# A change to a kernel

A Trainium2 kernel in raw Bass. Each change is traced through the code before it is run; then its result is given, and at the end why.

## The inputs

From the reference program:

~~~python
kernel_name = 'mk_adj_preln_d4_adj_r2_c4ac04'
~~~

The reference program's inputs, by name, type and shape:

~~~text
x: float32 [64, 128, 256]
adj: int32 [128, 128]
L0_gnn_Wq: float32 [256, 256]
L0_gnn_bq: float32 [256]
L0_gnn_Wk: float32 [256, 256]
L0_gnn_bk: float32 [256]
L0_gnn_Wv: float32 [256, 256]
L0_gnn_bv: float32 [256]
L0_gnn_Wo: float32 [256, 256]
L0_gnn_bo: float32 [256]
L1_gnn_W: float32 [256, 512]
L1_gnn_b: float32 [256]
L2_gnn_W_heads: float32 [4, 256, 256]
L2_gnn_a_heads: float32 [4, 512]
L2_gnn_W_out: float32 [1024, 256]
L2_gnn_a_out: float32 [512]
L2_gnn_w1: float32 [256, 256]
L2_gnn_b1: float32 [256]
L2_gnn_w2: float32 [256, 256]
L2_gnn_b2: float32 [256]
L2_gnn_ln_gamma: float32 [256]
L2_gnn_ln_beta: float32 [256]
L3_gnn_W: float32 [256, 128]
L3_gnn_a: float32 [2, 128, 1]
~~~

## The kernel

This version passes the check below. Parts that the changes do not touch are left out, as marked.

~~~python
import numpy as np
import concourse.bass as bass
from concourse import mybir
from contextlib import ExitStack
FP32 = mybir.dt.float32
BF16 = mybir.dt.bfloat16
F32R = mybir.dt.float32r
INT32 = mybir.dt.int32
ALU = mybir.AluOpType
ACT = mybir.ActivationFunctionType
AX = mybir.AxisListType
N = 128
D = 256
KC = D // N
G = 2
H0, DH = 8, 32
# ... lines 17 to 26 left out
    def group(self, lag):
        g = self.t - lag
        there = not isinstance(g, int) or 0 <= g < self.groups
        return there, g, (self.phase - lag) % 2
# ... lines 31 to 41 left out
def positive(n):
    return not isinstance(n, int) or n > 0
def build_program(nc, x, adj, L0_gnn_Wq, L0_gnn_bq, L0_gnn_Wk, L0_gnn_bk, L0_gnn_Wv, L0_gnn_bv, L0_gnn_Wo,
# ... lines 45 to 53 left out
    with ctx:
        def sb(name, shape, dt=FP32):
            return ctx.enter_context(nc.sbuf_tensor(name, shape, dt))
        def sem(name):
            return ctx.enter_context(nc.semaphore(name))
        x_all = sb("x_all", [N, B, D])
        wh_f = sb("wh_f", [N, KC, DH])
# ... lines 61 to 64 left out
        ident = consts[:, 0:N]
# ... lines 66 to 68 left out
        ident_bf = sb("ident_bf", [N, N], BF16)
# ... lines 70 to 73 left out
        hide0 = sb("hide0", [N, 4, N], BF16)
# ... lines 75 to 80 left out
        bq_c = sb("bq_c", [N, KC])
# ... lines 82 to 101 left out
        probs = sb("probs", [N, 4, 4, N])
        probsT = sb("probsT", [N, 4, 4, N])
        negtop0 = sb("negtop0", [N, 4, 4])
        sum0 = sb("sum0", [N, 2, 4, 4])
        rsum0 = sb("rsum0", [N, 4, 4])
        rwide0 = sb("rwide0", [N, 4, 4 * DH])
# ... lines 108 to 132 left out
        with ExitStack() as early:
# ... lines 134 to 139 left out
            with ExitStack() as layer0:
                sb_0 = taker(layer0)
                wqT_hi, wqT_lo, wkT_hi, wkT_lo, wvT_hi, wvT_lo = [
# ... lines 143 to 145 left out
                hT_hi = sb_0("hT_hi", [N, KC, G, N], F32R)
                hT_lo = sb_0("hT_lo", [N, KC, G, N], F32R)
                qT = sb_0("qT", [N, KC, G, N])
                kT = sb_0("kT", [N, KC, G, N])
                v1 = sb_0("v1", [N, 2, G, H0, DH])
# ... lines 151 to 167 left out
        bank = [ctx.enter_context(nc.psum_tensor(f"bank{i}", [N, 512], FP32)) for i in range(8)]
        raw = probsT[:, :, :, :].rearrange("p a b n -> p (a b n)").rearrange("p (w c d) -> p w c d", w=4, c=2)
# ... lines 170 to 182 left out
        class Pre:
            def __init__(self, k):
# ... lines 185 to 187 left out
                self.bias = sem(f"bias{k}")
                self.x = sem(f"x_done{k}")
        pre = [Pre(k) for k in range(4)]
        def pre_dve(dve, k, at):
            there, g, p = at.group(-2)
            if not there:
                return
            s = pre[k]
            if k == 0:
                dve.wait_ge(x_loaded[p], (g - p) * 8 + 16)
            for c in range(G):
                last = nc.vector.bn_stats(st[:, p, c, :], x_all[:, bass.ds(g * G + c, 1), :].rearrange("p a d -> p (a d)"))
            last.then_inc(s.stats, 1)
        def stats_written(dve, k, at):
            there, g, p = at.group(-2)
            if there:
                dve.wait_ge(pre[k].stats, g * 2 + 1)
        def moments_dve(k, at):
            there, g, p = at.group(-2)
            if not there:
                return
            s = pre[k]
            for c in range(G):
                last = nc.vector.bn_aggr(mv[:, p, c, :], st[:, p, c, :])
            last.then_inc(s.stats, 1)
        def pre_pool(pool, k, at):
# ... lines 214 to 220 left out
            nc.gpsimd.tensor_tensor(var_eps[:, p, :], mv[:, p, :, 1], eps_tile[:, :], ALU.add).then_inc(s.norm, 1)
# ... lines 222 to 224 left out
            nc.gpsimd.tensor_tensor(mean_rstd[:, p, :], mv[:, p, :, 0], rstd[:, p, :], ALU.mult).then_inc(s.norm, 1)
            pool.wait_ge(s.norm, g * 4 + 3)
            nc.gpsimd.tensor_tensor(shift[:, p, :], mean_rstd[:, p, :], minus_one[:, :], ALU.mult).then_inc(s.norm, 1)
        def pre_act(act, k, at, lag=-1):
            there, g, p = at.group(lag)
            if not there:
                return
            s = pre[k]
            act.wait_ge(s.norm, g * 4 + 4)
            for c in range(G):
                last = nc.scalar.activation(h[:, p, c, :], x_all[:, bass.ds(g * G + c, 1), :].rearrange("p a d -> p (a d)"),
                                            ACT.Relu, bias=shift[:, p, c:c + 1], scale=rstd[:, p, c:c + 1])
            last.then_inc(s.h, 1)
        def x_group(g):
            return x_all[:, bass.ds(g * G, G), :]
        def bias_pool(pool, k, at, row):
            there, g, p = at.group(0)
            if not there:
                return
            pool.wait_ge(pre[k].h, g + 1)
            nc.gpsimd.tensor_tensor(x_group(g), x_group(g), row[:, :, :].broadcast_to([N, G, D]), ALU.add).then_inc(pre[k].bias, 1)
        hT0_hi = sem("hT0_hi")
        hT0_lo = sem("hT0_lo")
        hT0_full = sem("hT0_full")
        q_full = sem("q_full")
        k_full = sem("k_full")
        v_full = sem("v_full")
        q_ready = sem("q_ready")
# ... lines 253 to 258 stand in the diff
        pT0_act = sem("pT0_act")
        pT0_dve = sem("pT0_dve")
        av_full = sem("av_full")
        rsum0_step = sem("rsum0_step")
        rT_full = sem("rT_full")
        rT_ready = sem("rT_ready")
        aT_ready = sem("aT_ready")
        o_full = sem("o_full")
        hd_ready = sem("hd_ready")
        hdT_full = sem("hdT_full")
        w1_lo = sem("w1_lo")
        hdT_ready = [sem("hdT_hi_ready"), sem("hdT_lo_ready")]
        ahT_full = sem("ahT_full")
        ahT_ready = [sem("ahT_hi_ready"), sem("ahT_lo_ready")]
        o1_full = sem("o1_full")
        hT2_full = sem("hT2_full")
# ... lines 275 to 284 left out
        w_hi = sem("w_hi")
        w_lo = sem("w_lo")
# ... lines 287 to 333 left out
        def load(dst, src):
            FIRST_LOADS.append((dst, src))
# ... lines 336 to 339 left out
        for dst, src in ((bq_c, L0_gnn_bq), (bk_c, L0_gnn_bk), (bv_c, L0_gnn_bv), (b1_c, L2_gnn_b1)):
            load(dst[:, :], src)
        load(bo_row[:, 0, :], L0_gnn_bo.partition_broadcast(N))
        def load(dst, src):
            LATER_LOADS.append((dst, src))
        load(raw1[:, :, :], L1_gnn_W.rearrange("(c p) e -> p c e", p=N))
        for dst, src in ((degb_row, L1_gnn_b), (b2_row, L2_gnn_b2),
                         (gamma_row, L2_gnn_ln_gamma), (beta_row, L2_gnn_ln_beta)):
            load(dst[:, 0, :], src.partition_broadcast(N))
# ... lines 349 to 362 left out
        def _(sp):
            for dst, src in FIRST_LOADS:
                sp.dma_start(dst, src).then_inc(loads_done, 16)
            for g in range(2):
                sp.dma_start(x_group(g), x_d[:, g * G:(g + 1) * G, :]).then_inc(x_loaded[g], 16)
            for dst, src in LATER_LOADS:
                sp.dma_start(dst, src).then_inc(later_loads_done, 16)
# ... lines 370 to 378 left out
        def _(pool):
# ... lines 380 to 397 left out
            if PHASES > 2:
                pool.wait_ge(pre[1].x, NG)
                def step2(at):
                    there, g, p = at.group(4)
                    if there:
                        pool.wait_ge(y_step, g * 3 + 3)
                        nc.gpsimd.tensor_tensor(var_y[:, :], mv_y[:, :, 1], eps_tile[:, :], ALU.add).then_inc(y_norm, 1)
# ... lines 405 to 408 left out
                    if there:
                        pool.wait_ge(yn_ready, g + 1)
                        nc.gpsimd.tensor_tensor(y[:, :], y[:, :], gamma_row[:, :, :].broadcast_to([N, G, D]),
                                                ALU.mult).then_inc(yg_ready, 1)
                        pool.wait_ge(yg_ready, g + 1)
                        nc.gpsimd.tensor_tensor(x_group(g), x_group(g), y[:, :], ALU.add).then_inc(pre[2].x, 1)
                run_steps(pool, NG, step2, deepest=4)
            if PHASES > 3:
                pool.wait_ge(pre[2].x, NG)
                run_steps(pool, NG, lambda at: pre_pool(pool, 3, at), 4)
        @block.vector
        def _(dve):
            count = [0]
            def link(ins):
                count[0] += 1
                ins.then_inc(dve_setup, 1)
# ... lines 425 to 430 stand in the diff
                nc.vector.tensor_scalar(hide0[:, i, :], adj_f[:, :], 0.0, HIDE, ALU.is_equal, ALU.mult)
            link(nc.vector.tensor_scalar(edge[:, :], adj_f[:, :], 0.0, 0.0, ALU.not_equal, ALU.add, accum_out=edges[:, :]))
            link(nc.vector.reciprocal(poison[:, :], edges[:, :]))
            link(nc.vector.tensor_scalar(poison[:, :], poison[:, :], 0.0, None, ALU.mult))
            assert count[0] == MASKS_DONE
            for c in range(KC):
                link(nc.vector.tensor_scalar(bv_wide[:, c, :], ones[:, :], bv_c[:, c:c + 1], None, ALU.mult))
            assert count[0] == BV_DONE
            for i, dst in ((1, wkT_hi), (3, woT)):
                dve.wait_ge(weights_T, i + 1)
                nc.vector.tensor_copy(dst[:, :, :], bank[i][:, :].rearrange("p (c o) -> p c o", c=2)).then_inc(weights_dve, 1)
            dve.wait_ge(weights_act, 2)
            dve.wait_ge(weights_dve, 1)
            for i, lo, hi in ((0, wqT_lo, wqT_hi), (1, wkT_lo, wkT_hi), (2, wvT_lo, wvT_hi)):
                nc.vector.tensor_tensor(lo[:, :, :], bank[i][:, :].rearrange("p (c o) -> p c o", c=2), hi[:, :, :].bitcast(FP32),
# ... lines 446 to 451 left out
            link(nc.vector.tensor_tensor(bo_row[:, 0, :], bank[7][:, 0:D], bo_row[:, 0, :], ALU.add))
# ... lines 453 to 462 left out
            def late_part(i):
                if i == 0:
                    dve.wait_ge(later_loads_done, LATER_LOADED)
                    for k in range(4):
                        nc.vector.tensor_scalar(hide2[:, k, :], adj_f[:, :], 0.0, HIDE, ALU.is_le, ALU.mult)
                    late(nc.vector.reduce_sum(deg[:, :], adj_f[:, :], AX.X))
                    late(nc.vector.tensor_scalar(degb_row[:, 0, :], degb_row[:, 0, :], deg[:, :], None, ALU.mult))
                    late(nc.vector.tensor_scalar(neg3[:, :], adj_f[:, :], -1.0, 1.0, ALU.mult, ALU.add))
                    late(nc.vector.tensor_scalar(neg3[:, :], neg3[:, :], NEG, None, ALU.mult))
                if i in (1, 2):
                    s = i - 1
                    for hh in range(H2):
                        late(nc.vector.tensor_tensor(prod4, wh[:, :, hh, :], av[:, hh, s:s + 1, :].broadcast_to([N, KC, D]), ALU.mult))
                        late(nc.vector.reduce_sum(wh_f[:, :, s * H2 + hh], prod4, AX.X))
                if i in (0, 3):
                    s = i // 3
                    for k in (slice(0, H2), slice(H2, H2 * KC)):
                        late(nc.vector.tensor_tensor(prod8, wout[:, k, 0:D], a_out_rows[:, s:s + 1, :].broadcast_to([N, H2, D]), ALU.mult))
                        late(nc.vector.reduce_sum(wout[:, k, D + s], prod8, AX.X))
                if i == 3:
                    for s in range(2):
                        late(nc.vector.tensor_tensor(prod3, w3[:, :, 0:F3], a3_rows[:, s:s + 1, :].broadcast_to([N, KC, F3]), ALU.mult))
                        late(nc.vector.reduce_sum(w3[:, :, F3 + s], prod3, AX.X))
            def step0(at):
                f, g, p = at.group(0)
                b, gb, pb = at.group(1)
                z, gz, _ = at.group(2)
                def probs_T(r):
# ... lines 491 to 497 stand in the diff
                    nc.vector.tensor_tensor(x_group(gz), bank[2][:, :].rearrange("p (c d) -> p c d", c=G), x_group(gz),
                                            ALU.add).then_inc(pre[0].x, 1)
                if f:
                    dve.wait_ge(k_full, g + 1)
                    if positive(g):
                        dve.wait_ge(s0_full, g * 4)
                    for c in range(KC):
                        last = nc.vector.tensor_scalar(kT[:, c], bank[0][:, c * 256:(c + 1) * 256].rearrange("p (c n) -> p c n", c=G),
                                                       bk_c[:, c:c + 1], None, ALU.add)
# ... lines 507 to 554 stand in the diff
            assert late_count[0] == LATE_DONE
            def step1(at):
                pre_dve(dve, 1, at)
                f, g, p = at.group(0)
                b, gb, pb = at.group(1)
                stats_written(dve, 1, at)
                if f:
                    for ready, hi, lo, b0 in ((hdT_ready, hdT_hi, hdT_lo, 0), (ahT_ready, ahT_hi, ahT_lo, 2)):
                        dve.wait_ge(ready[0], g + 1)
                        nc.vector.tensor_tensor(lo[:, p], bank[b0 + p][:, :].rearrange("p (k c n) -> p k c n", k=KC, c=G),
                                                hi[:, p].bitcast(FP32), ALU.subtract).then_inc(ready[1], 1)
                moments_dve(1, at)
                n, gn, pn = at.group(-1)
                if n:
                    dve.wait_ge(pre[1].h, gn + 1)
                    if positive(gn - 1):
                        dve.wait_ge(hdT_full, gn - 1)
                    nc.vector.tensor_scalar(hd[:, pn], h[:, pn], deg[:, :], None, ALU.mult).then_inc(hd_ready, 1)
                if b:
                    dve.wait_ge(o1_full, gb + 1)
                    dve.wait_ge(pre[1].bias, gb + 1)
                    nc.vector.tensor_tensor(x_group(gb), bank[4 + pb][:, :].rearrange("p (c d) -> p c d", c=G), x_group(gb),
                                            ALU.add).then_inc(pre[1].x, 1)
# ... lines 578 to 584 left out
            def step2(at):
# ... lines 586 to 590 left out
                def elu_head(i):
                    dve.wait_ge(hd2_exp, gm * 4 + i + 1)
                    nc.vector.tensor_scalar(em[:, i % 2], em[:, i % 2], 1.0, -1.0, ALU.min, ALU.add).then_inc(hd2_elu, 1)
# ... lines 594 to 605 left out
                def soft(c):
                    dve.wait_ge(scores2, g * 2 + c + 1)
                    nc.vector.scalar_tensor_tensor(probs[:, c], probs[:, c], LEAK2, probs[:, c], ALU.mult, ALU.max).then_inc(soft2, 1)
                    dve.wait_ge(soft2, g * 4 + c * 2 + 1)
                    nc.vector.tensor_reduce(negtop2[:, c, :], probs[:, c], AX.X, ALU.max, negate=True).then_inc(soft2, 1)
                def normalise(c):
# ... lines 612 to 614 left out
                    nc.vector.tensor_tensor(probs[:, c], probs[:, c], rsum2[:, c, :].unsqueeze(2).broadcast_to([N, H2, N]),
                                            ALU.mult).then_inc(soft2n, 1)
# ... lines 617 to 621 left out
                if f:
# ... lines 623 to 625 left out
                    nc.vector.tensor_scalar(left[:, :], bank[0][0:64, 0:N], left_mul[0:64], left_add[0:64], ALU.mult, ALU.add)
                    nc.vector.tensor_scalar(right_rows[:, :], bank[0][0:64, 0:N], right_mul[0:64], right_add[0:64],
                                            ALU.mult, ALU.add).then_inc(lr_step, 1)
                    dve.wait_ge(lr_step, g * 2 + 1)
                    nc.vector.tensor_tensor(right[:, :, :], right_rows[:, :].unsqueeze(1).broadcast_to([64, H2, N]),
                                            head_rows[0:64], ALU.mult).then_inc(lr_step, 1)
# ... lines 632 to 635 left out
                if e:
# ... lines 637 to 639 left out
                    nc.vector.tensor_tensor(y[:, :], bank[7][:, :].rearrange("p (c d) -> p c d", c=G),
                                            b2_row[:, :, :].broadcast_to([N, G, D]), ALU.add).then_inc(y_step, 1)
# ... lines 642 to 662 left out
                if l:
                    dve.wait_ge(scores3, gl + 1)
                    nc.vector.scalar_tensor_tensor(t3[:, 0], t3[:, 0], LEAK2, t3[:, 0], ALU.mult, ALU.max).then_inc(top3, 1)
                    dve.wait_ge(top3, gl * 2 + 1)
                    nc.vector.tensor_reduce(negtop[:, :], t3[:, 0], AX.X, ALU.max, negate=True).then_inc(top3, 1)
                pre_dve(dve, 2, at)
                stats_written(dve, 2, at)
                if l:
# ... lines 671 to 673 left out
                    for c in range(G):
                        last = nc.vector.tensor_scalar(t3[:, 0, c, :], t3[:, 0, c, :], rsum3[:, c:c + 1], None, ALU.mult)
# ... lines 676 to 678 left out
                moments_dve(2, at)
# ... lines 680 to 683 left out
                if e:
                    dve.wait_ge(y_norm, ge * 2 + 2)
                    for c in range(G):
                        last = nc.vector.tensor_scalar(y[:, c, :], y[:, c, :], mv_y[:, c, 0:1], rstd_y[:, c:c + 1],
                                                       ALU.subtract, ALU.mult)
# ... lines 689 to 694 left out
                if l:
                    dve.wait_ge(at3_exp, gl + 1)
                    nc.vector.tensor_scalar(em3[:, :, :, :], em3[:, :, :, :], 1.0, -1.0, ALU.min, ALU.add).then_inc(at3_elu, 1)
# ... lines 698 to 702 left out
                if o2:
# ... lines 704 to 711 left out
                    for c in range(G):
                        last = nc.vector.tensor_scalar(diag[:, 0, c, :], ident, wh2[:, po, c, D + 1:D + 2], None, ALU.mult)
# ... lines 714 to 717 left out
                if isinstance(at.t, int) and at.t == 0:
                    for i, (lo, w, hi) in enumerate(((wh_lo, wh, wh_hi), (wout_lo, wout, wout_hi))):
                        dve.wait_ge(w_hi, i + 1)
                        nc.vector.tensor_tensor(flat(lo), flat(w), flat(hi).bitcast(FP32), ALU.subtract).then_inc(w_lo, 1)
# ... lines 722 to 724 left out
            def step3(at):
                n, gn, _ = at.group(-1)
# ... lines 727 to 729 left out
                pre_dve(dve, 3, at)
# ... lines 731 to 735 left out
                if m:
                    xs = x_all[:, bass.ds(gm * G, G), F3:D]
                    nc.vector.tensor_tensor(xs, xs, h3[:, at.quarter(1), :, 0:F3], ALU.add)
                stats_written(dve, 3, at)
                if e:
                    dve.wait_ge(rsum4, ge + 1)
                    for c in range(G):
                        xs = x_all[:, bass.ds(ge * G + c, 1), 0:F3].rearrange("p a d -> p (a d)")
                        last = nc.vector.scalar_tensor_tensor(xs, bank[4][:, c * F3:(c + 1) * F3], rsum3[:, c:c + 1], xs, ALU.mult, ALU.add)
                    last.then_inc(pre[3].x, 1)
                moments_dve(3, at)
                if m:
                    dve.wait_ge(scores4, gm + 1)
                    nc.vector.scalar_tensor_tensor(t3[:, pm], t3[:, pm], LEAK3, t3[:, pm], ALU.mult, ALU.max).then_inc(soft4, 1)
                    dve.wait_ge(soft4, gm * 3 + 1)
                    nc.vector.tensor_tensor(t3[:, pm], t3[:, pm], neg3[:, :].unsqueeze(1).broadcast_to([N, G, N]), ALU.add).then_inc(soft4, 1)
                if f:
# ... lines 753 to 755 left out
                    for c in range(G):
                        last = nc.vector.tensor_scalar(diag[:, p, c, :], ident, h3[:, at.quarter(0), c, F3 + 1:F3 + 2], None, ALU.mult)
                    last.then_inc(diag3, 1)
                if m:
                    dve.wait_ge(soft4, gm * 3 + 2)
                    nc.vector.tensor_reduce(negtop[:, :], t3[:, pm], AX.X, ALU.max, negate=True).then_inc(soft4, 1)
                if n:
                    dve.wait_ge(hT3_full, gn + 1)
                    if positive(gn):
                        dve.wait_ge(w3_full, gn)
                    nc.vector.tensor_copy(hT[:, :, :, :], bank[0][:, :].rearrange("p (k c n) -> p k c n", k=KC, c=G)).then_inc(hT3, 1)
            if PHASES > 3:
                dve.wait_ge(pre[2].x, NG)
                run_steps(dve, NG, step3, 4)
        @block.scalar
        def _(act):
            def step0(at):
                f, g, p = at.group(0)
                b, gb, pb = at.group(1)
                def probs_T(r):
# ... lines 776 to 789 stand in the diff
                    act.wait_ge(q_full, g + 1)
                    if positive(g):
# ... lines 792 to 828 stand in the diff
                act.wait_ge(weights_T, i + 1)
                nc.scalar.copy(dst[:, :, :], bank[i][:, :].rearrange("p (c o) -> p c o", c=2)).then_inc(weights_act, 1)
            run_steps(act, NG, step0)
            def step1(at):
                f, g, p = at.group(0)
                if f:
                    act.wait_ge(hdT_full, g + 1)
                    if positive(g - 1):
                        act.wait_ge(o1_full, g - 1)
                    nc.scalar.copy(hdT_hi[:, p], bank[p][:, :].rearrange("p (k c n) -> p k c n", k=KC, c=G)).then_inc(hdT_ready[0], 1)
                    act.wait_ge(ahT_full, g + 1)
                    nc.scalar.copy(ahT_hi[:, p], bank[2 + p][:, :].rearrange("p (k c n) -> p k c n", k=KC, c=G)).then_inc(ahT_ready[0], 1)
                n, gn, _ = at.group(-1)
                if n and positive(gn - 1):
                    act.wait_ge(ahT_full, gn - 1)
                pre_act(act, 1, at)
            if PHASES > 1:
                act.wait_ge(pre[0].x, NG)
                act.wait_ge(weights_T, 6)
                nc.scalar.copy(adjT[:, :], bank[6][:, 0:N]).then_inc(weights_act, 1)
                for i in range(2):
                    act.wait_ge(weights_T, 7 + i)
                    nc.scalar.copy(w1T_hi[:, i * 2:i * 2 + 2, :], bank[4 + i][:, :].rearrange("p (c o) -> p c o", c=2)).then_inc(weights_act, 1)
                run_steps(act, NG, step1)
            def step2(at):
# ... lines 854 to 857 left out
                def high_agg(i):
# ... lines 859 to 862 left out
                    nc.scalar.copy(aggT_hi[:, dc, :, c, :], bank[3 + (2 + i) % 4][:, :].rearrange("p (h n) -> p h n", h=H2)).then_inc(agg_hi, 1)
                def exp_head(i):
# ... lines 865 to 867 left out
                    nc.scalar.activation(em[:, i % 2], bank[3 + i % 2][:, :].rearrange("p (k n) -> p k n", k=KC),
                                         ACT.Exp).then_inc(hd2_exp, 1)
                def high_head(i, gm):
# ... lines 871 to 873 left out
                    nc.scalar.copy(headsT_hi[:, i].rearrange("p k c n -> p k (c n)"), em[:, i % 2]).then_inc(hd2_hi, 1)
                def scores_out(c):
# ... lines 876 to 878 left out
                    nc.scalar.activation(probs[:, c], bank[1 + c][:, :].rearrange("p (h n) -> p h n", h=H2),
                                         ACT.Identity).then_inc(scores2, 1)
                def exp_scores(c):
                    act.wait_ge(soft2, g * 4 + c * 2 + 2)
                    for hh in range(H2):
                        last = nc.scalar.activation(probs[:, c, hh, :], probs[:, c, hh, :], ACT.Exp, bias=negtop2[:, c, hh:hh + 1],
                                                    accum_out=sum2[:, c, hh:hh + 1])
                    last.then_inc(exp2, 1)
                def probs_T(c):
                    act.wait_ge(pT2_full, gm * 2 + c + 1)
                    if positive(gm) and c == 0:
                        act.wait_ge(agg_full, gm * 4)
                    nc.scalar.copy(probsT[:, c], bank[3 + c][:, :].rearrange("p (h n) -> p h n", h=H2)).then_inc(pT2_ready, 1)
                if m:
                    probs_T(0)
                if o2:
                    high_head(3, go)
                if m:
                    probs_T(1)
                    if not positive(gm):
                        act.wait_ge(w_lo, 2)
# ... lines 900 to 909 left out
                if l:
# ... lines 911 to 915 left out
                    for c in range(G):
                        last = nc.scalar.activation(t3[:, 0, c, :], bank[7][:, c * N:(c + 1) * N], ACT.Identity,
                                                    bias=wh2[:, pl, c, D:D + 1])
# ... lines 919 to 921 left out
                if l:
                    act.wait_ge(top3, gl * 2 + 2)
                    for c in range(G):
                        last = nc.scalar.activation(t3[:, 0, c, :], t3[:, 0, c, :], ACT.Exp, bias=negtop[:, c:c + 1],
# ... lines 926 to 933 left out
                if l:
# ... lines 935 to 937 left out
                    nc.scalar.copy(p3T[:, :, :], bank[7][:, 0:G * N].rearrange("p (c n) -> p c n", c=G)).then_inc(pT3_ready, 1)
# ... lines 939 to 941 left out
                if l:
# ... lines 943 to 945 left out
                    nc.scalar.activation(em3[:, :, :, :], bank[7][:, :].rearrange("p (k c n) -> p k c n", k=KC, c=G),
                                         ACT.Exp).then_inc(at3_exp, 1)
                if o2:
# ... lines 949 to 951 left out
                    nc.scalar.copy(wh2[:, po, 0, :], bank[5][:, 0:D + 2]).then_inc(wh2_act, 1)
                n, gn, _ = at.group(-1)
                if n and positive(gn - 1):
                    act.wait_ge(agg_full, (gn - 1) * 4)
                pre_act(act, 2, at)
                if n and not positive(gn):
                    act.wait_ge(late_setup, LATE_DONE)
                    for hi, w in ((wh_hi, wh), (wout_hi, wout)):
                        nc.scalar.copy(flat(hi), flat(w)).then_inc(w_hi, 1)
# ... lines 961 to 963 left out
                if l:
# ... lines 965 to 967 left out
                    for c in range(KC):
                        last = nc.scalar.activation(uT[:, c], bank[7][:, c * 256:(c + 1) * 256].rearrange("p (c n) -> p c n", c=G),
                                                    ACT.Relu, bias=b1_c[:, c:c + 1])
# ... lines 971 to 974 left out
            def step3(at):
# ... lines 976 to 978 left out
                if m:
# ... lines 980 to 982 left out
                    for c in range(G):
                        last = nc.scalar.activation(t3[:, pm, c, :], bank[2][:, c * N:(c + 1) * N], ACT.Identity,
                                                    bias=h3[:, at.quarter(1), c, F3:F3 + 1])
                    last.then_inc(scores4, 1)
                if l:
# ... lines 988 to 990 left out
                    nc.scalar.copy(p3T[:, :, :], bank[3][:, 0:G * N].rearrange("p (c n) -> p c n", c=G)).then_inc(pT4_ready, 1)
                if f:
# ... lines 993 to 995 left out
                    nc.scalar.copy(h3[:, at.quarter(0)], bank[1][:, 0:G * (F3 + 2)].rearrange("p (c d) -> p c d", c=G)).then_inc(h3_ready, 1)
                n, gn, _ = at.group(-1)
                if n and positive(gn - 1):
                    act.wait_ge(hT3_full, gn - 1)
                pre_act(act, 3, at)
                if m:
# ... lines 1002 to 1004 left out
                    for c in range(G):
                        last = nc.scalar.activation(t3[:, pm, c, :], t3[:, pm, c, :], ACT.Exp, bias=negtop[:, c:c + 1],
# ... lines 1007 to 1012 left out
        def _(pe):
            pe.wait_ge(loads_done, LOADED)
            for i in range(4):
                for k in range(KC):
                    for c in range(KC):
                        last = nc.tensor.transpose(bank[i][:, (k * KC + c) * N:(k * KC + c + 1) * N], raw[:, i, c, k * N:(k + 1) * N], ident)
                last.then_inc(weights_T, 1)
            pe.wait_ge(dve_setup, BV_DONE)
            pe.wait_ge(weights_dve, 2)
            for k in range(KC):
                last = nc.tensor.matmul(bank[7][:, 0:D], bv_wide[:, k, :], woT[:, k, :], start=(k == 0), stop=(k == KC - 1))
            last.then_inc(weights_T, 1)
            pe.wait_ge(weights_dve, 7)
            pe.wait_ge(dve_setup, BO_DONE)
            def transpose_group(dst, src):
                for k in range(KC):
                    for c in range(G):
                        last = nc.tensor.transpose(dst[:, (k * G + c) * N:(k * G + c + 1) * N], src[:, c, k * N:(k + 1) * N], ident)
                return last
            def step0(at):
# ... lines 1033 to 1040 stand in the diff
                                                        src[:, k].rearrange("p c n -> p (c n)"),
                                                        start=(k == 0 and w is w_hi and src is hT_hi), stop=(k == KC - 1 and src is hT_lo))
                    return last
                def values(c):
                    for k in range(KC):
                        for src, w in ((hT_hi, wvT_hi), (hT_hi, wvT_lo), (hT_lo, wvT_hi)):
                            last = nc.tensor.matmul(bank[1][:, c * D:(c + 1) * D], src[:, k, c, :], w[:, k, :],
                                                    start=(k == 0 and src is hT_hi and w is wvT_hi), stop=(k == KC - 1 and src is hT_lo))
                    return last
                def probs_T(r):
                    pe.wait_ge(p0_ready, gb * 4 + r + 1)
                    if positive(gb) and r == 0:
# ... lines 1053 to 1070 stand in the diff
                        for k in range(KC):
                            for src, w in ((att0T_hi, woT_hi), (att0T_hi, woT_lo), (att0T_lo, woT_hi)):
                                last = nc.tensor.matmul(bank[2][:, c * D:(c + 1) * D], src[:, k, c, :], w[:, k, :],
                                                        start=(k == 0 and src is att0T_hi and w is woT_hi),
# ... lines 1075 to 1110 stand in the diff
                            for r in range(4):
# ... lines 1112 to 1130 stand in the diff
                b, gb, pb = at.group(1)
                if f:
                    pe.wait_ge(hd_ready, g + 1)
                    if positive(g - 1):
                        pe.wait_ge(hdT_ready[1], g - 1)
                    transpose_group(bank[p], hd[:, p]).then_inc(hdT_full, 1)
                    if positive(g - 1):
                        pe.wait_ge(ahT_ready[1], g - 1)
                    for k in range(KC):
                        for c in range(G):
                            last = nc.tensor.matmul(bank[2 + p][:, (k * G + c) * N:(k * G + c + 1) * N], h[:, p, c, k * N:(k + 1) * N],
                                                    adjT[:, :], start=True, stop=True)
                    last.then_inc(ahT_full, 1)
                if b:
                    pe.wait_ge(hdT_ready[1], gb + 1)
                    pe.wait_ge(ahT_ready[1], gb + 1)
                    if positive(gb - 1):
                        pe.wait_ge(pre[1].x, gb - 1)
                    for c in range(G):
                        for k in range(2 * KC):
                            src_hi, src_lo = (src[:, pb, k % KC, c, :] for src in ((hdT_hi, hdT_lo) if k < KC else (ahT_hi, ahT_lo)))
                            o = bank[4 + pb][:, c * D:(c + 1) * D]
# ... lines 1153 to 1156 left out
            if PHASES > 1:
                pe.wait_ge(pre[0].x, NG)
                pe.wait_ge(later_loads_done, LATER_LOADED)
                nc.tensor.transpose(bank[6][:, 0:N], adj_f[:, :], ident).then_inc(weights_T, 1)
                for i in range(2):
                    for k in range(KC):
                        for c in range(KC):
                            last = nc.tensor.transpose(bank[4 + i][:, (k * KC + c) * N:(k * KC + c + 1) * N],
                                                       raw1[:, c, (i * KC + k) * N:(i * KC + k + 1) * N], ident)
# ... lines 1166 to 1169 left out
            def step2(at):
# ... lines 1171 to 1175 left out
                def agg(i):
# ... lines 1177 to 1181 left out
                    nc.tensor.matmul(bank[3 + (2 + i) % 4][:, :], h[:, pm, c, dc * N:(dc + 1) * N],
                                     probsT[:, c].rearrange("p h n -> p (h n)"), start=True, stop=True).then_inc(agg_full, 1)
# ... lines 1184 to 1208 left out
                if m:
                    for c in range(G):
# ... lines 1211 to 1213 left out
                        for hh in range(H2):
                            last = nc.tensor.transpose(bank[3 + c][:, hh * N:(hh + 1) * N], probs[:, c, hh, :], ident)
# ... lines 1216 to 1225 left out
                if e:
                    pe.wait_ge(u_ready, ge + 1)
                    for c in range(G):
                        for k in range(KC):
                            nc.tensor.matmul(bank[7][:, c * D:(c + 1) * D], uT[:, k, c, :], ffn2[:, k, :], start=(k == 0), stop=False)
                        for k in range(KC):
                            last = nc.tensor.matmul(bank[7][:, c * D + k * N:c * D + (k + 1) * N], outT[:, k, c, :], ident,
# ... lines 1233 to 1236 left out
                if f:
# ... lines 1238 to 1240 left out
                    for c in range(G):
                        nc.tensor.matmul(bank[1 + c][:, :], ident_bf[:, :], hide2[:, :, :], start=True, stop=False)
                    for c in range(G):
                        rows = slice(c * 32, (c + 1) * 32)
                        nc.tensor.matmul(bank[1 + c][:, :], left[rows, :], right[rows].rearrange("p h n -> p (h n)"),
# ... lines 1246 to 1249 left out
                if l:
# ... lines 1251 to 1253 left out
                    nc.tensor.matmul(bank[7][:, 0:G * N], ident_bf[:, :], hide2[:, 0:G, :], start=True, stop=False)
# ... lines 1255 to 1259 left out
                if m:
                    if not positive(gm):
                        pe.wait_ge(w_lo, 2)
# ... lines 1263 to 1265 left out
                if l:
                    pe.wait_ge(p3_ready, gl + 1)
                    for c in range(G):
                        last = nc.tensor.transpose(bank[7][:, c * N:(c + 1) * N], t3[:, 0, c, :], ident)
# ... lines 1270 to 1298 left out
            def step3(at):
                n, gn, pn = at.group(-1)
# ... lines 1301 to 1309 left out
                if l:
# ... lines 1311 to 1313 left out
                    for c in range(G):
                        last = nc.tensor.transpose(bank[3][:, c * N:(c + 1) * N], t3[:, pl, c, :], ident)
# ... lines 1316 to 1332 left out
                if n:
                    pe.wait_ge(pre[3].h, gn + 1)
                    if positive(gn):
                        pe.wait_ge(hT3, gn)
# ... lines 1337 to 1365 left out
~~~

## The check

Each version is built for the chip and then run in the instruction-level simulator with its race detector on. The run must end, and the outputs must be finite and agree with the reference within bounds. A version can fail by a data race, a semaphore race, a deadlock, NaN or inf, wrong values, a read of memory that it has not written, or a refusal by the build. The simulator fills memory that was never written with NaN and refuses most reads of bytes that still belong to an earlier tile.

## Change 1, to the kernel above

~~~diff
--- before.py
+++ after.py
@@ -253,6 +253,7 @@
         k_ready = sem("k_ready")
         v_ready = sem("v_ready")
         s0_full = sem("s0_full")
+        masked0 = sem("masked0")
         top0_step = sem("top0_step")
         p0_ready = sem("p0_ready")
         pT0_full = sem("pT0_full")
@@ -425,6 +426,7 @@
                 dve.wait_ge(dve_setup, count[0])
             dve.wait_ge(loads_done, LOADED)
             dve.wait_ge(pool_setup, 1)
+            nc.vector.tensor_scalar(bq_c[:, :], bq_c[:, :], float(DH) ** -0.5, None, ALU.mult)
             link(nc.vector.tensor_copy(adj_f[:, :], adj_i[:, :]))
             nc.vector.tensor_copy(ident_bf[:, :], ident)
             for i in range(4):
@@ -491,7 +493,16 @@
                     dve.wait_ge(pT0_full, gb * 4 + r + 1)
                     if positive(gb) and r == 1:
                         dve.wait_ge(av_full, gb)
-                    nc.vector.tensor_copy(probsT[:, r], bank[3][:, :].rearrange("p (k n) -> p k n", k=4)).then_inc(pT0_dve, 1)
+                    nc.vector.tensor_copy(probsT[:, r], bank[3 if r == 1 else 2][:, :].rearrange("p (k n) -> p k n", k=4)).then_inc(pT0_dve, 1)
+                def top(r):
+                    dve.wait_ge(masked0, g * 4 + r + 1)
+                    nc.vector.tensor_reduce(negtop0[:, r, :], probs[:, r], AX.X, ALU.max, negate=True).then_inc(top0_step, 1)
+                def masked(r):
+                    if positive(g):
+                        dve.wait_ge(pT0_full, g * 4 - 3 + r)
+                    dve.wait_ge(s0_full, g * 4 + r + 1)
+                    nc.vector.tensor_tensor(probs[:, r], bank[4 + r][:, :].rearrange("p (k n) -> p k n", k=4),
+                                            hide0[:, :, :], ALU.add).then_inc(masked0, 1)
                 if z:
                     dve.wait_ge(o_full, gz + 1)
                     dve.wait_ge(pre[0].bias, gz + 1)
@@ -507,48 +518,50 @@
                     last.then_inc(k_ready, 1)
                 if b:
                     probs_T(1)
-                pre_dve(dve, 0, at)
-                stats_written(dve, 0, at)
-                if b:
                     dve.wait_ge(p0_ready, gb * 4 + 4)
                     if positive(gb):
                         dve.wait_ge(rT_full, gb)
                     nc.vector.reciprocal(rsum0[:, :, :], sum0[:, pb]).then_inc(rsum0_step, 1)
-                moments_dve(0, at)
-                if b:
                     dve.wait_ge(rsum0_step, gb * 2 + 1)
                     nc.vector.tensor_scalar(rwide0[:, :, :].rearrange("p i (r e) -> p (i r) e", e=DH),
                                             rsum0[:, :, :].rearrange("p i r -> p (i r)").unsqueeze(2).broadcast_to([N, 4 * 4, DH]),
                                             poison[:, :], None, ALU.add).then_inc(rsum0_step, 1)
+                if f:
+                    if positive(g):
+                        dve.wait_ge(p0_ready, g * 4)
+                    masked(0)
+                    masked(1)
+                    top(0)
+                    masked(2)
+                    top(1)
+                if b:
                     probs_T(3)
                 n, gn, _ = at.group(-1)
+                if f:
+                    masked(3)
                 if n:
                     dve.wait_ge(hT0_hi, gn + 1)
                     nc.vector.tensor_tensor(hT_lo[:, :, :, :], bank[0][:, :].rearrange("p (k c n) -> p k c n", k=KC, c=G),
                                             hT_hi[:, :, :, :].bitcast(FP32), ALU.subtract).then_inc(hT0_lo, 1)
+                if f:
+                    top(2)
                 if b:
                     dve.wait_ge(av_full, gb + 1)
                     dve.wait_ge(rT_ready, gb + 1)
-                    if positive(gb):
-                        dve.wait_ge(o_full, gb)
                     nc.vector.tensor_tensor(att0T[:, :, :, :], bank[2][:, :].rearrange("p (k c n) -> p k c n", k=KC, c=G),
                                             rsumT[:, :, :, :], ALU.mult).then_inc(aT_ready, 1)
                     dve.wait_ge(aT_ready, gb * 3 + 1)
+                    if positive(gb):
+                        dve.wait_ge(o_full, gb)
                     nc.vector.tensor_copy(att0T_hi[:, :, :, :], att0T[:, :, :, :]).then_inc(aT_ready, 1)
                     dve.wait_ge(aT_ready, gb * 3 + 2)
                     nc.vector.tensor_tensor(att0T_lo[:, :, :, :], att0T[:, :, :, :], att0T_hi[:, :, :, :].bitcast(FP32),
                                             ALU.subtract).then_inc(aT_ready, 1)
-                def top(r):
-                    dve.wait_ge(s0_full, g * 4 + r + 1)
-                    nc.vector.tensor_reduce(negtop0[:, r, :], bank[4 + r][:, :].rearrange("p (k n) -> p k n", k=4), AX.X,
-                                            ALU.max, negate=True).then_inc(top0_step, 1)
-                    dve.wait_ge(top0_step, g * 8 + 2 * r + 1)
-                    nc.vector.tensor_scalar(negtop0[:, r, :], negtop0[:, r, :], float(DH) ** -0.5, None, ALU.mult).then_inc(top0_step, 1)
-                if f:
-                    if positive(g):
-                        dve.wait_ge(p0_ready, g * 4)
-                    for r in range(4):
-                        top(r)
+                if f:
+                    top(3)
+                pre_dve(dve, 0, at)
+                stats_written(dve, 0, at)
+                moments_dve(0, at)
                 if isinstance(at.t, int) and 0 <= at.t < 4:
                     late_part(at.t)
             run_steps(dve, NG, step0)
@@ -776,14 +789,12 @@
                     act.wait_ge(pT0_full, gb * 4 + r + 1)
                     if positive(gb) and r == 0:
                         act.wait_ge(av_full, gb)
-                    nc.scalar.copy(probsT[:, r], bank[2][:, :].rearrange("p (k n) -> p k n", k=4)).then_inc(pT0_act, 1)
+                    nc.scalar.copy(probsT[:, r], bank[2 - r // 2][:, :].rearrange("p (k n) -> p k n", k=4)).then_inc(pT0_act, 1)
                 def exp(r, g, p):
-                    act.wait_ge(top0_step, g * 8 + r * 2 + 2)
-                    if positive(g) and r == 0:
-                        act.wait_ge(pT0_full, g * 4)
+                    act.wait_ge(top0_step, g * 4 + r + 1)
                     for i in range(4):
-                        last = nc.scalar.activation(probs[:, r, i, :], bank[4 + r][:, i * N:(i + 1) * N], ACT.Exp,
-                                                    bias=negtop0[:, r, i:i + 1], scale=float(DH) ** -0.5,
+                        last = nc.scalar.activation(probs[:, r, i, :], probs[:, r, i, :], ACT.Exp,
+                                                    bias=negtop0[:, r, i:i + 1],
                                                     accum_out=sum0[:, p, i, r:r + 1])
                     last.then_inc(p0_ready, 1)
                 if f:
@@ -792,37 +803,36 @@
                         act.wait_ge(s0_full, g * 4)
                     for c in range(KC):
                         last = nc.scalar.activation(qT[:, c], bank[1][:, c * 256:(c + 1) * 256].rearrange("p (c n) -> p c n", c=G),
-                                                    ACT.Identity, bias=bq_c[:, c:c + 1])
+                                                    ACT.Identity, bias=bq_c[:, c:c + 1], scale=float(DH) ** -0.5)
                     last.then_inc(q_ready, 1)
                 if b:
-                    exp(2, gb, pb)
+                    exp(3, gb, pb)
                     probs_T(0)
-                    exp(3, gb, pb)
+                    probs_T(2)
                 n, gn, _ = at.group(-1)
+                if n and positive(gn - 1):
+                    act.wait_ge(hT0_full, gn - 1)
+                pre_act(act, 0, at)
+                if f:
+                    exp(0, g, p)
+                if n:
+                    act.wait_ge(hT0_full, gn + 1)
+                    if positive(gn):
+                        act.wait_ge(v_full, gn)
+                    nc.scalar.copy(hT_hi[:, :, :, :], bank[0][:, :].rearrange("p (k c n) -> p k c n", k=KC, c=G)).then_inc(hT0_hi, 1)
                 if f:
                     act.wait_ge(v_full, g + 1)
                     if positive(g - 1):
                         act.wait_ge(av_full, g - 1)
                     nc.scalar.copy(v1[:, p, :, :, :].rearrange("p c h e -> p (c h e)"), bank[1][:, :]).then_inc(v_ready, 1)
                 if b:
-                    probs_T(2)
-                if n:
-                    act.wait_ge(hT0_full, gn + 1)
-                    if positive(gn):
-                        act.wait_ge(v_full, gn)
-                    nc.scalar.copy(hT_hi[:, :, :, :], bank[0][:, :].rearrange("p (k c n) -> p k c n", k=KC, c=G)).then_inc(hT0_hi, 1)
-                if b:
                     act.wait_ge(rT_full, gb + 1)
                     if positive(gb):
                         act.wait_ge(aT_ready, gb * 3 - 2)
                     nc.scalar.copy(rsumT[:, :, :, :], bank[3][:, :].rearrange("p (k c n) -> p k c n", k=KC, c=G)).then_inc(rT_ready, 1)
-                ahead, ga, _ = at.group(-2)
-                if ahead and positive(ga - 1):
-                    act.wait_ge(hT0_full, ga - 1)
-                pre_act(act, 0, at, -2)
-                if f:
-                    exp(0, g, p)
+                if f:
                     exp(1, g, p)
+                    exp(2, g, p)
             act.wait_ge(pool_setup, 1)
             act.wait_ge(loads_done, LOADED)
             for i, dst in ((0, wqT_hi), (2, wvT_hi)):
@@ -1033,8 +1043,8 @@
                 f, g, p = at.group(0)
                 b, gb, pb = at.group(1)
                 z, gz, _ = at.group(2)
-                def project_T(dst, w_hi, w_lo):
-                    for o in range(KC):
+                def project_T(dst, w_hi, w_lo, parts=(0, 1)):
+                    for o in parts:
                         for k in range(KC):
                             for w, src in ((w_hi, hT_hi), (w_lo, hT_hi), (w_hi, hT_lo)):
                                 last = nc.tensor.matmul(dst[:, o * G * N:(o + 1) * G * N], w[:, k, o * N:(o + 1) * N],
@@ -1053,18 +1063,28 @@
                         pe.wait_ge(pre[0].x, gb)
                     if positive(gb) and r == 1:
                         pe.wait_ge(rT_ready, gb)
-                    if r == 2:
+                    if r == 2 and f:
+                        pe.wait_ge(q_ready, g + 1)
+                    if r == 3:
                         pe.wait_ge(pT0_act, gb * 2 + 1)
-                    if r == 3:
-                        pe.wait_ge(pT0_dve, gb * 2 + 1)
                     for k in range(4):
-                        last = nc.tensor.transpose(bank[2 + r % 2][:, k * N:(k + 1) * N], probs[:, r, k, :], ident)
+                        last = nc.tensor.transpose(bank[(2, 3, 1, 2)[r]][:, k * N:(k + 1) * N], probs[:, r, k, :], ident)
                     last.then_inc(pT0_full, 1)
+                def scores(k):
+                    for c in range(G):
+                        for r in range(4):
+                            i = k * G + c
+                            rows = slice(r * DH, (r + 1) * DH)
+                            last = nc.tensor.matmul(bank[4 + r][:, i * N:(i + 1) * N], qT[rows, k, c, :], kT[rows, k, c, :],
+                                                    start=True, stop=True)
+                            if i == KC * G - 1:
+                                last.then_inc(s0_full, 1)
                 if f:
                     pe.wait_ge(hT0_lo, g + 1)
                     if positive(g):
                         pe.wait_ge(v_ready, g)
                     project_T(bank[1], wqT_hi, wqT_lo).then_inc(q_full, 1)
+                    project_T(bank[0], wkT_hi, wkT_lo, (0,))
                 if z:
                     pe.wait_ge(aT_ready, gz * 3 + 3)
                     for c in range(G):
@@ -1075,36 +1095,39 @@
                                                         stop=(k == KC - 1 and src is att0T_lo))
                     last.then_inc(o_full, 1)
                 if f:
-                    project_T(bank[0], wkT_hi, wkT_lo).then_inc(k_full, 1)
+                    project_T(bank[0], wkT_hi, wkT_lo, (1,)).then_inc(k_full, 1)
                 if b:
                     probs_T(0)
                     probs_T(1)
-                if f:
+                    probs_T(2)
+                if f:
+                    if positive(g):
+                        pe.wait_ge(masked0, g * 4)
+                    pe.wait_ge(k_ready, g + 1)
                     pe.wait_ge(q_ready, g + 1)
+                    scores(0)
+                    scores(1)
+                if f:
+                    if positive(g):
+                        pe.wait_ge(pT0_act, g * 2)
                     values(0)
                     values(1).then_inc(v_full, 1)
-                if b:
-                    probs_T(2)
-                    probs_T(3)
                 n, gn, pn = at.group(-1)
                 if n:
                     pe.wait_ge(pre[0].h, gn + 1)
                     if positive(gn):
                         pe.wait_ge(k_ready, gn)
                     transpose_group(bank[0], h[:, pn]).then_inc(hT0_full, 1)
-                if f:
-                    if positive(g):
-                        pe.wait_ge(p0_ready, g * 4)
-                    for r in range(4):
-                        nc.tensor.matmul(bank[4 + r][:, :], ident_bf[:, :], hide0[:, :, :], start=True, stop=False)
                 if b:
+                    probs_T(3)
                     pe.wait_ge(rsum0_step, gb * 2 + 2)
-                    pe.wait_ge(pT0_dve, gb * 2 + 2)
+                    pe.wait_ge(pT0_dve, gb * 2 + 1)
                     for i in range(KC * G):
                         last = nc.tensor.transpose(bank[3][:, i * N:(i + 1) * N], rwide0[:, i, :], ident)
                     last.then_inc(rT_full, 1)
+                if b:
                     pe.wait_ge(v_ready, gb + 1)
-                    pe.wait_ge(pT0_act, gb * 2 + 2)
+                    pe.wait_ge(pT0_dve, gb * 2 + 2)
                     for k in range(KC):
                         for c in range(G):
                             i = k * G + c
@@ -1112,19 +1135,6 @@
                                 last = nc.tensor.matmul(bank[2][r * DH:(r + 1) * DH, i * N:(i + 1) * N], v1[:, pb, c, k * 4 + r, :],
                                                         probsT[:, r, i, :], start=True, stop=True)
                     last.then_inc(av_full, 1)
-                def scores(k):
-                    for c in range(G):
-                        for r in range(4):
-                            i = k * G + c
-                            rows = slice(r * DH, (r + 1) * DH)
-                            last = nc.tensor.matmul(bank[4 + r][:, i * N:(i + 1) * N], qT[rows, k, c, :], kT[rows, k, c, :],
-                                                    start=False, stop=(i == KC * G - 1))
-                            if i == KC * G - 1:
-                                last.then_inc(s0_full, 1)
-                if f:
-                    pe.wait_ge(k_ready, g + 1)
-                    scores(0)
-                    scores(1)
             run_steps(pe, NG, step0)
             def step1(at):
                 f, g, p = at.group(0)
~~~

### Trace

1. Hunks in order.
- New semaphore `masked0`.
- DVE setup: `bq_c` is multiplied in place by DH**-0.5.
- DVE `probs_T`: bank 3 for r=1, bank 2 for r=3. New `masked(r)` adds `hide0` to bank 4+r and writes `probs[:, r]`. `top(r)` now reads `probs`.
- DVE step order: the reciprocal and `rwide0` come earlier, masks and tops are interleaved, the `o_full` wait moves below the `att0T` product, and `pre_dve`/moments go to the end.
- ACT: `probs_T` reads bank 2 for r=0 and bank 1 for r=2. `exp` works in place on `probs` and waits `top0_step` g*4+r+1. qT gets a scale. Three exps run in the group's own step and `exp(3)` in the next. `pre_act` changes from lag -2 to lag -1.
- PE: `project_T` is split into parts; `probs_T` uses banks (2,3,1,2); scores lose the mask matmul and move up; new waits on `masked0`, `pT0_act`, `q_ready`; before AV the `pT0_act` wait is replaced by `pT0_dve` gb*2+2.

2. `bq_c`. Is the scaled bias ordered before ACT reads it? It is written after `dve.wait_ge(loads_done, LOADED)`, and later DVE instructions are linked to `dve_setup`. PE waits `dve_setup, BO_DONE` before projecting, and ACT waits `q_full, g + 1`. The Trainium skill describes the DVE queue as strict FIFO, so a later DVE completion covers the earlier write. Algebra: scale*(Wq h) + scale*bq is the old q times the scale, which matches the scale taken out of `exp`. Closed.

3. Scores in PSUM. Formerly the mask matmul had start=True and each score accumulated. Now each 128-column score has `start=True, stop=True`. By the Trainium skill's PSUM page, a first matmul clears bits over the bank and not data, and no later matmul adds to these columns, so finished columns keep their data. Row tile r writes only bank 4+r. Reuse: `pe.wait_ge(masked0, g * 4)` covers the four DVE reads of group g-1. Closed.

4. `masked(r)` operands: one PSUM input, one BF16 SBUF input, FP32 SBUF output, all [N,4,N]. The page allows one PSUM tensor input on VectorE. `hide0` was written in setup before the linked `edge` instruction. The overwrite of `probs[:, r]` waits `pT0_full, g * 4 - 3 + r`, which for g=1, r=0 is 1, the transpose of group 0, r=0. For r=3 it is 4. Correct. `negtop0` is protected by `p0_ready, g * 4`.

5. Counts. `top0_step` now rises by 4 a group: g=0 gives 1..4, g=1 gives 5..8, and `exp` waits g*4+r+1. `pT0_act` rises for r=0,2; `pT0_dve` for r=1,3. `p0_ready` order is exp 0,1,2, then 3 in the next step: still r order. Closed.

6. Can a middle step, t=1, deadlock?
- PE: q(1), half of k, the rest of k, then transposes 0,1,2 of group 0. Transpose 2 needs `q_ready` 2, the first ACT item.
- Scores(1) need `masked0` 4, done in step 0. Values need `pT0_act` 2, which ACT gives before `pre_act`.
- PE then transposes group 2's h, which needs `pre[0].h` 3; ACT does this before `exp(0)`. Then come transpose 3, rwide and AV.
- DVE: masked 0,1, top 0, masked 2, top 1, probs_T(3), which needs PE's transpose 3. masked(3) needs that too, then `hT0_hi` from ACT, which follows exp(0). Top(0) has already released exp(0).
- ACT exp(1), exp(2) are last and have top(1), top(2) ahead of them in DVE.
No cycle appears.

7. Bank 1 in the last step. At t=NG, f is false, so `if r == 2 and f` skips the `q_ready` wait. Bank 1 holds values of group NG-1, read by the v1 copy. Transpose 2 waits `p0_ready, gb * 4 + r + 1` = gb*4+3, posted by exp(2), which ACT issues after the v1 copy in step NG-1. ACT is strict FIFO, so the copy is finished. Closed.

8. `pre_act` at lag -1. `h[:, p]` of group gn overwrites that of gn-2, and `act.wait_ge(hT0_full, gn - 1)` covers the read. DVE moments for group t+2 come after `hT0_hi` for group t+1, which implies that the norms of earlier groups on that slot are done. Pool's own guard on `rstd`/`shift` is in lines left out; nothing is concluded from it.

9. `att0T` before the `o_full` wait. PE reads only `att0T_hi`/`att0T_lo`, and those writes still follow `o_full, gb`. The `att0T` reuse is behind the z block's `o_full, gz + 1`. Closed.

10. AV's reads of `probsT`. AV reads `probsT[:, r, i, :]` for r=0..3. Writers: ACT for r=0 and r=2, DVE for r=1 and r=3. The waits directly before it are `v_ready, gb + 1` and `pT0_dve, gb * 2 + 2`. The old `pT0_act, gb * 2 + 2` is gone. Does another wait supply it?
- When f holds and g>0, PE has executed `pe.wait_ge(pT0_act, g * 2)` before values, and g*2 = gb*2+2. Covered.
- At t=NG, group(0) gives `there` false while group(1) gives gb=NG-1. The whole f block, with that wait, is not emitted.

11. Among the remaining PE waits at t=NG:
- Transpose 3 waits `pT0_act, gb * 2 + 1`, which is ACT's r=0 copy only.
- `pT0_dve` gb*2+2 comes from DVE's r=3 copy, which waits `pT0_full` gb*4+4; that is PE's own transpose.
- `rsum0_step` gb*2+2 derives from `p0_ready` gb*4+4, exp(3), issued before ACT's probs_T(0) and probs_T(2).
- `v_ready` gb+1 came a step earlier.
- `rT_ready` gb belongs to the previous group.
None follows ACT's write of `probsT[:, 2]`. ACT's write itself waits only `pT0_full` gb*4+3, so it and AV's r=2 matmuls are unordered.

12. Could the drain be absent? The z block at lag 2 must process gz=NG-1, and `pre[0].x` must reach NG for `act.wait_ge(pre[0].x, NG)`. So the step with b present and f absent must run. `there` is false only for an integer t outside the range, and the passing code's PE loop needed its `if f` guards for it.

13. Weighing. Banks, counts, arithmetic and the steady cycle close. The unordered pair of step 11 does not: ACT's copy into `probsT[:, 2]` against PE's AV read in the first drain step. It exists on every schedule as a missing order, even where ACT happens to finish in time, and a race detector should report it. The forecast is a data race.

Verdict before the run: it fails with a data race (chance of passing: 6 in 100).

### Result

The version failed with a data race.

~~~text
RaceCondition: Single-core race (core 0)
READ(probsT) without proper synchronization with prior op WRITE(probsT) which is Activation instruction #801, but this READ is only synchronized with Activation instructions through #800.
Prior Instruction I-3757 : ACT TensorCopy wait:S[pT0_full]>=127 out=[dt.float32@probsT_set+1024:[[2048, 128], [1, 512]]] in=[dt.float32@bank1_set:[[512, 128], [1, 512]]]  update:S[pT0_act]++1
Current Instruction I-6189 :  PE Matmult out=[dt.float32@bank2_set+32768:[[512, 32], [1, 128]]] in=[dt.float32@probsT_set+1024:[[2048, 128], [1, 128]], dt.float32@v1_set+576:[[1024, 128], [1, 32]]] start_tensor_calc=True stop_tensor_calc=True tile_size=(128, 32) tile_position=(0, 64) 
~~~

## Trying a fix

Steps 10 and 11 found this fault. `pT0_full>=127` is ACT's r=2 copy for gb=31 at `probsT_set+1024`; PE's r=2 AV read at `tile_position=(0, 64)` lacks the dropped `pT0_act, gb * 2 + 2` wait. AV needs that count itself, because the wait before `values(0)` vanishes with f.

~~~diff
--- before.py
+++ after.py
@@ -1128,4 +1128,5 @@
                 if b:
                     pe.wait_ge(v_ready, gb + 1)
+                    pe.wait_ge(pT0_act, gb * 2 + 2)
                     pe.wait_ge(pT0_dve, gb * 2 + 2)
                     for k in range(KC):
~~~

ACT posts `pT0_act` twice a group, for r=0 and r=2, so gb*2+2 covers both copies before AV, with or without f. No deadlock is added: both copies need only transposes that PE issued earlier, and ACT makes them before its `rT_full` wait. In steady steps the wait is already met. A fault in the left-out Pool guards or after the last AV could still be hidden, but the printed bank reuses close. Chance of passing: 93 in 100.

The patched version passed the check.

The pass confirms that the dropped ACT wait was the fault the check reported; the patched version was not run on a chip. The patch cures it and gives up no part of the change: where `f` holds, `values(0)` has already waited for that count. The forecast's "need only transposes that PE issued earlier" is false: ACT's r=0 copy also waits `av_full, gb` for gb>0, and both copies follow `exp(3, gb, pb)`, which needs DVE's `top0_step`.

## Why change 1 failed

Before the change, AV's own wait `pT0_act, gb * 2 + 2` stood under `if b` and protected its reads of ACT's two copies in each step that runs AV. The deciding rule, from the code and the message: a cross-engine read must follow a wait on that write's increment or on one that implies it. The Trainium skill calls engines independent and unsynchronised access to the same memory a real hazard, so a chip could read stale `probsT`; not run.

The trace in hindsight. Steps 10 and 11 decided it, and they hold. Step 8 left Pool's guard open on left-out lines, and steps 2 and 4 rest on in-order completion of DVE and on constants that are not printed; the patched version keeps those lines and passed, which settles them for the simulator alone. The trace named no second fault, and the run showed none.

To carry over. When a consumer's wait is dropped because a new wait under `if f` implies it, check the pipeline's drain step, where `f` is false but the consumer under `if b` still runs.
